# A change to a kernel

A Trainium2 kernel in raw Bass. Each change is traced through the code before it is run; then its result is given, and at the end why.

## The inputs

From the reference program:

~~~python
kernel_name = 'mk_prb_d1_jaxref_r4_2d5e0e'
~~~

The reference program's inputs, by name, type and shape:

~~~text
L0_attn_x: float32 [2, 2048, 512]
L0_attn_Wq: float32 [16, 32, 32]
L0_attn_Wdkv: float32 [16, 128, 32]
L0_attn_Wuk: float32 [16, 128, 32]
L0_attn_Wuv: float32 [16, 128, 32]
L0_attn_ln_g: float32 [16, 128]
L0_attn_ln_b: float32 [16, 128]
L0_attn_Wo_h: float32 [16, 32, 32]
L0_attn_Wo: float32 [512, 512]
L0_attn_bo: float32 [512]
L0_ffn_gate_w: float32 [512, 8]
L0_ffn_gate_b: float32 [8]
L0_ffn_expert_w: float32 [8, 512, 512]
L0_ffn_expert_b: float32 [8, 512]
~~~

## The kernel

This version passes the check below. Parts that the changes do not touch are left out, as marked.

~~~python
import numpy as np
import concourse.bass as bass
from concourse import mybir
from contextlib import ExitStack
def layer_kernel(nc, x, Wq, Wdkv, Wuk, Wuv, ln_g, ln_b, Wo_h, Wo, bo,
                 gate_w, gate_b, expert_w, expert_b, out):
    f32, f16, u32, i32 = mybir.dt.float32, mybir.dt.float16, mybir.dt.uint32, mybir.dt.int32
    ALU, ACT, AX = mybir.AluOpType, mybir.ActivationFunctionType, mybir.AxisListType.X
    ds = bass.ds
    B, S, E = x.shape
    H, L, HD = Wdkv.shape
    NE = gate_w.shape[1]
    P = 128
    KB = E // P
    HK = P // HD
    CH = 512
    CT = CH // P
    NC = S // CH
    ST = S // P
    BH = B * H
# ... lines 21 to 24 left out
    NT = B * ST
# ... lines 26 to 38 left out
    with ctx:
        def sb(name, shape, dt):
            return ctx.enter_context(nc.sbuf_tensor(name, shape, dt))
# ... lines 42 to 45 left out
        w_hi = sb("w_hi", [P, NE, KB * E], f16)
        w_lo = sb("w_lo", [P, NE, KB * E], f16)
        eb_bc = sb("eb_bc", [P, NE, E], f32)
        comb_hl = sb("comb_hl", [P, 2, KB, E], f16)
        bo_bc = sb("bo_bc", [P, E], f32)
# ... lines 51 to 57 stand in the diff
        eps = sb("eps", [P, 1], f32)
        ws_col = sb("ws_col", [P, 1], f32)
        deny = sb("deny", [P, P], f16)
        later = sb("later", [P, P], f16)
        iota = sb("iota", [P, PT], f32)
        chosen = sb("chosen", [P, TOP, NT, NE], f16)
        place = sb("place", [P, TOP, NT], u32)
        place_at = sb("place_at", [P, TOP, NT], u32)
        expert_of = sb("expert_of", [P, PT], i32)
        upper = sb("upper", [P, P], f16)
# ... lines 68 to 72 left out
        x_g0 = sb("x_g0", [P, 2 * E], f16)
        def carve(arena):
            at = [0]
            def take(n, dt=f32):
# ... lines 77 to 79 left out
                assert at[0] <= arena.shape[1], at[0]
                return a if dt == f32 else a.bitcast(dt)
            return take
        t0 = carve(arena1)
        t0(2 * CT * E)
        wdkv = t0(H * HD)
        wuk = t0(H * HD)
        wuv = t0(H * HD)
        wc = t0(H * HD)
# ... lines 89 to 94 stand in the diff
        b_t = t0(H)
        center = t0(P)
        bdo = t0(KB * P).rearrange("p (k c) -> p k c", k=KB)
        wo_raw = t0(4 * E).rearrange("p (n c) -> p n c", n=4)
# ... lines 99 to 106 stand in the diff
        x16 = tA(CT * 2 * E, f16).rearrange("p (t z c) -> p t z c", t=CT, z=2)
        xT = [tA(2 * KB * P, f16).rearrange("p (z k c) -> p z k c", z=2, k=KB) for _ in range(2)]
# ... lines 109 to 122 stand in the diff
        idxf = sb("idxf", [P, CT, 8], f32)
        attn = arena1[:, :].rearrange("p (t g d) -> p t g d", t=ST, g=BH)
        tB = carve(arena2)
        probs = [tB(2 * CH) for _ in range(4)]
        q_st = [tB(S, f16) for _ in range(2)]
        k_st = [tB(S, f16) for _ in range(2)]
        v_sb = [tB(ST * V1).rearrange("p (j f) -> p j f", j=ST) for _ in range(2)]
        ot = [tB(CH) for _ in range(2)]
# ... lines 131 to 150 left out
        xg_T = [tD(2 * KB * P, f16).rearrange("p (z k c) -> p z k c", z=2, k=KB) for _ in range(2)]
        y_sb = [tD(E) for _ in range(2)]
        xc = [tD(E) for _ in range(B)]
        o16 = [tD(2 * E, f16).rearrange("p (z c) -> p z c", z=2) for _ in range(B)]
        oT = [tD(2 * KB * P, f16).rearrange("p (z k c) -> p z k c", z=2, k=KB) for _ in range(B)]
        acc = [tD(E) for _ in range(B)]
        y_g = [[tD(E) for _ in range(TOP)] for _ in range(B)]
        x_g = [x_g0[:, :]] + [y_g[q // 2][q % 2].bitcast(f16) for q in range(1, AHEAD_G)]
        PS = ctx.enter_context(nc.psum_tensor("PS", [P, 8, CH], f32))
# ... lines 160 to 167 stand in the diff
            "counted cnt_ps cnt_done placed dveR id_zero id_done ids_in "
            "cur_done xg_in0 xg_in1 xg_in2 xg_in3 gt_ps gT_done z_ps half_done y_done y_st0 y_st1 "
            "xc_in0 xc_in1 o_hi_done o_lo_done otp_ps oT_done proj_ps yg_in0 yg_in1 gather_at acc_done out_done0 out_done1 dveE dve_z"
        ).split()}
        def linker(engine, semaphore, base=0):
            n = [0]
            def link(ins):
                n[0] += 1
                ins.then_inc(semaphore, 1)
                engine.wait_ge(semaphore, count(base + n[0]))
            return link, n
# ... lines 179 to 181 left out
        def count(n):
            return n + START
        def start(engine, part):
            for semaphore in [s[name] for name in s if name not in FROM_ZERO][part::5]:
                engine.sem_inc(semaphore, START)
# ... lines 187 to 192 left out
        block = ctx.enter_context(nc.Block())
        x_v = x.rearrange("b (g p) d -> b p g d", p=P)
        q_v = q_dram.rearrange("z (b k r) s -> z b r k s", b=B, k=KB)
# ... lines 196 to 202 stand in the diff
        def ahead_tile(i, p, o, more):
            q = p + o
            if q < 0 or (q >= PER_IT and not more):
                return None
            ii = i + q // PER_IT
            q %= PER_IT
            return ii * PER_IT + q, q // CT, q % CT, ii
        def run_tiles(engine, step):
            for p in range(-ROWS_AHEAD, 0):
# ... lines 212 to 217 left out
        QUERIES_AHEAD, TURN_AHEAD, ROWS_AHEAD = 2, 3, 4
# ... lines 219 to 230 left out
        UNITS = head_units()
        NU = len(UNITS)
        LAST = {max(k for k, un in enumerate(UNITS) if un[0] == c): c for c in range(NC)}
        FIRST = {min(k for k, un in enumerate(UNITS) if un[0] == c): c for c in range(NC)}
        PIECES = [(i, p, min(CH, P * (i + 1) - CH * p)) for i in range(ST) for p in range(i // CT + 1)]
        NP_ = len(PIECES)
        PV_LAG = 2
# ... lines 238 to 243 stand in the diff
        ND = len(DIAG)
        def parts(k):
            c, j, (wa, wb), off, _m = UNITS[k]
            return [(0, wa), (1, wb)] if off == CH else [(0, off + wb)]
        EXPS_TO = [sum(len(parts(q)) for q in range(k + 1)) for k in range(NU)]
        NX = EXPS_TO[-1]
        S2_RING, S1_RING = 3, 3
        assert NX % S2_RING == 0
        def exps(it, kk):
            u, k = divmod(kk, NU)
# ... lines 254 to 267 left out
        def _(sp):
            start(sp, 0)
            sp.dma_start(wdkv.rearrange("p (h d) -> p h d", h=H), Wdkv.rearrange("h l d -> l h d")).then_inc(s["w_in"], 16)
            sp.dma_start(wuk.rearrange("p (h d) -> p h d", h=H), Wuk.rearrange("h l d -> l h d")).then_inc(s["w_in"], 16)
            sp.dma_start(wuv.rearrange("p (h d) -> p h d", h=H), Wuv.rearrange("h l d -> l h d")).then_inc(s["w_in"], 16)
            sp.wait_ge(s["zeroed"], count(1))
            for j in range(HK):
                r = slice(HD * j, HD * (j + 1))
                sp.dma_start(bdq[r, :, r], Wq.rearrange("(k j) i o -> j i k o", j=HK)[j]).then_inc(s["wqo_in"], 16)
                sp.dma_start(bdo[r, :, r], Wo_h.rearrange("(k j) e d -> j e k d", j=HK)[j]).then_inc(s["wqo_in"], 16)
# ... lines 278 to 289 stand in the diff
                    sp.wait_ge(s["xn_done"], count(n + 1))
                    sp.dma_start(x_in[u], x_v[u][:, ds((ii + 1) * CT, CT), :]).then_inc(s[f"x_in{u}"], 16)
                at = ahead_tile(i, p, 0, more)
                if at and at[2] % 2:
                    n, u, tl, ii = at
                    h = tl // 2
                    sp.wait_ge(s["kl_done"], count(n + 1))
                    for z, a in enumerate((k_hi, k_lo)):
                        sp.dma_start(k_v[z][u][:, :, ds(ii * CH + h * 2 * P, 2 * P)],
                                     a[:, :, h * 2 * P:(h + 1) * 2 * P]).then_inc(s[f"k_out{h}"], 16)
                    if tl == CT - 1:
                        sp.wait_ge(s["v_done"], count(n + 1))
# ... lines 302 to 304 left out
                if at and at[2] % 2:
                    n, u, tl, ii = at
                    h = tl // 2
                    sp.wait_ge(s["xl_done"], count(n + 1))
                    sp.dma_start(xn_v[u][:, ds(ii * CT + h * 2, 2), :],
                                 x16[:, h * 2:h * 2 + 2].rearrange("p t z c -> p t (z c)")).then_inc(s[f"x_out{h}"], 16)
                at = ahead_tile(i, p, QUERIES_AHEAD, more)
                if at and at[2] % 2:
                    n, u, tl, ii = at
                    h = tl // 2
                    sp.wait_ge(s["ql_done"], count(n + 1))
# ... lines 316 to 319 left out
            wait_stored(sp)
            def load_head(bh, u):
                for st, dram, order in ((q_st[u], q_dram, (0, 0, 1)), (k_st[u], k_dram, (0, 1, 0))):
                    for g, z in enumerate(order):
                        sp.dma_start(st[HD * g:HD * (g + 1), :], dram[z][ds(bh * HD, HD), :]).then_inc(s[f"ld{u}"], 16)
                sp.dma_start(v_sb[u], v_dram[ds(bh, 1), :, :, :].rearrange("o r j f -> (o r) j f")).then_inc(s[f"ld{u}"], 16)
            def max_row(sh, w, c):
                sp.wait_ge(s["mx_done"], count(sh * NC + c + 1))
                sp.sem_inc(s["row_at"], 1)
                for b in range(P // TR):
                    sp.dma_start(q_st[w][3 * HD:3 * HD + 1, c * CH:(c + 1) * CH].rearrange("o (r b i) -> o b r i", r=CT, i=TR)[:, b],
                                 mxT[TR * b:TR * b + CT, c, :]).then_inc(s[f"row_in{c}"], 16)
            def head_moves(sh, u, loads, more):
# ... lines 333 to 343 stand in the diff
                max_row(0, 0, c)
            for u in range(2):
                head_moves(u, u, u > 0, True)
            with sp.Fori(1, BH // 2 - 1) as it:
                for u in range(2):
                    head_moves(it * 2 + u, u, True, True)
            head_moves(BH - 2, 0, True, True)
            head_moves(BH - 1, 1, False, False)
            with sp.Fori(0, PT // 2) as i:
                for u in range(2):
                    sp.wait_ge(s["y_done"], count(i * 2 + u + 1))
                    sp.dma_start(y_dram[ds((i * 2 + u) * P, P), :], y_sb[u]).then_inc(s[f"y_st{u}"], 16)
            def residual(i, u):
                sp.dma_start(xc[u], xc_v[u][ds(i, 1), :, :].rearrange("t p d -> (t p) d")).then_inc(s[f"xc_in{u}"], 16)
            def result(i, u):
                sp.wait_ge(s["acc_done"], count(i * B + u + 1))
                sp.dma_start(out_v[u][ds(i, 1), :, :].rearrange("t p d -> (t p) d"), acc[u]).then_inc(s[f"out_done{u}"], 16)
# ... lines 361 to 368 left out
            for w in range(B):
                sp.wait_ge(s[f"out_done{w}"], count(16 * ST))
        @block.gpsimd
        def _(pool):
            g = nc.gpsimd
            start(pool, 1)
            link, _n = linker(pool, s["pool_link"])
# ... lines 376 to 385 left out
            g.sem_inc(s["zeroed"], 1)
            g.iota(iota[:], [[1, PT]], base=0, channel_multiplier=0, allow_small_or_imprecise_dtypes=True)
            g.iota(token_id[:], [[P, NT]], base=0, channel_multiplier=1)
            link(g.memset(zero_ids[:], 0))
            g.affine_select(out=upper[:], in_=upper[:], compare_op=ALU.is_gt, fill=0.0, base=0,
                            pattern=[[1, P]], channel_multiplier=-1)
            for m in (ident, ident16):
                g.affine_select(out=m[:], in_=m[:], compare_op=ALU.not_equal, fill=1.0, base=0,
                                pattern=[[-1, P]], channel_multiplier=1)
            g.affine_select(out=center, in_=center, compare_op=ALU.not_equal, fill=1.0 - 1.0 / L, base=0,
                            pattern=[[-1, P]], channel_multiplier=1)
            g.affine_select(out=deny[:], in_=deny[:], compare_op=ALU.not_equal, fill=FAR, base=0,
# ... lines 398 to 417 stand in the diff
                    pool.wait_ge(s["rs_done"], count(n + 1))
                    pool.wait_ge(s["tr2_ps"], count(n - 1))
                    g.tensor_tensor(xr[tl % 2].rearrange("p (h d) -> p h d", h=H), xn[:, tl, :].rearrange("p (h d) -> p h d", h=H),
                                    rs[tl % 2][:].unsqueeze(2).to_broadcast([P, H, HD]), ALU.mult).then_inc(s["xr_done"], 1)
            assert CT == KB
# ... lines 423 to 431 left out
            def mask(it, kk):
                c, j, _w, off, _m = UNITS[kk % NU]
                pool.wait_ge(s["exp_done"], count(exps(it, kk)))
                pool.sem_inc(s["mask_at"], 1)
                both = probs[kk % 4][:, 0:2 * off].rearrange("p (a s) -> p a s", a=2)
                wm, step = (2 * P, -P) if (c, j) == (0, 0) else (P, 0)
                g.affine_select(out=both[:, :, 0:wm], in_=both[:, :, 0:wm], compare_op=ALU.is_ge, fill=nought, base=0,
                                pattern=[[step, 2], [1, wm]], channel_multiplier=-1).then_inc(s["mask_done"], 1)
            def add_halves(it, q):
                pool.wait_ge(s["turned_done"], count(it * (2 * NC) + q + 1))
                pool.wait_ge(s["norm_done"], count(it * (2 * NC) + q))
                pool.sem_inc(s["sum_at"], 1)
                g.tensor_tensor(whole, turn2[:, q % 2, :, 0], turn2[:, q % 2, :, 1], ALU.add).then_inc(s["sum_done"], 1)
            def norm(it, q):
                u, c = divmod(q, NC)
                pool.wait_ge(s["rden_done"], count(it * (2 * NC) + q + 1))
# ... lines 448 to 455 stand in the diff
                    if 0 <= hk and (hk < 2 * NU or more) and hk % NU in LAST:
                        add_halves(it, (hk // NU) * NC + LAST[hk % NU])
                    hk = kk - NORM_LAG
                    if 0 <= hk and hk % NU in LAST:
                        norm(it, (hk // NU) * NC + LAST[hk % NU])
                    if ids_from is not None and ids_from + n < TOP * NT:
# ... lines 462 to 465 left out
            assert 2 * len(SPAN) >= TOP * NT
            pool.wait_ge(s["id_done"], 16 * TOP * NT)
            pool.dma_start(ids[:], id_dram.rearrange("(p t) o -> p (t o)", p=P)).then_inc(s["ids_in"], 16)
            with pool.Fori(2, BH // 2 - 1) as it:
# ... lines 470 to 475 stand in the diff
                    if first and q == 1:
                        pool.wait_ge(s["norm_done"], count(NC * BH))
                    pool.wait_ge(s["gt_ps"], count(n - AHEAD_G + 1))
                    g.tensor_copy(cur_id[:, q:q + 1], ids[:, ds(n, 1)]).then_inc(s["cur_done"], 1)
                    pool.wait_ge(s["cur_done"], count(n + 1))
                    pool.sem_inc(s["gather_at"], 1)
# ... lines 482 to 489 left out
            with pool.Fori(0, ST) as i:
                for u in range(B):
                    n = i * B + u
                    pool.wait_ge(s["acc_done"], count(n - 1))
                    g.tensor_copy(cur[:, TOP * u:TOP * (u + 1)],
                                  place[:, :, ds(i + u * ST, 1)].rearrange("p k o -> p (k o)")).then_inc(s["cur_done"], 1)
                    pool.wait_ge(s["cur_done"], count(PT + n + 1))
                    pool.sem_inc(s["gather_at"], 1)
# ... lines 498 to 502 left out
        def _(act):
            a = nc.scalar
            start(act, 2)
            with nc.allow_non_contiguous_dma(reason="small per-head vectors, once"):
                act.dma_start(g_t, ln_g.rearrange("h l -> l h")).then_inc(s["g_in"], 16)
                act.dma_start(b_t, ln_b.rearrange("h l -> l h")).then_inc(s["g_in"], 16)
# ... lines 509 to 514 left out
            a.activation(eb_bc[:].rearrange("p e c -> p (e c)"), eb_bc[:].rearrange("p e c -> p (e c)"), ACT.Copy,
                         scale=1.0 / TOP).then_inc(s["eb_done"], 1)
            for k in range(KB):
                act.wait_ge(s["wot_ps"], count(k + 1))
                a.activation(wo_t[:, k, :], PS[:, 6 + k % 2, :], ACT.Copy).then_inc(s["wot_done"], 1)
# ... lines 520 to 528 stand in the diff
                    n, u, tl, ii = at
                    act.wait_ge(s["tr2_ps"], count(n + 1))
                    act.wait_ge(s["vv_ps"], count(n - 1))
                    a.activation(xrT[tl % 2].rearrange("p k c -> p (k c)"), PS[:, 4, :], ACT.Copy).then_inc(s["xrt_done"], 1)
                at = ahead_tile(i, p, ROWS_AHEAD, more)
                if at:
                    n, u, tl, ii = at
                    act.wait_ge(s["xn_done"], count(n + 1))
                    act.wait_ge(s["tp_ps"], count(n - CT + 1))
                    act.wait_ge(s[f"x_out{tl // 2}"], count((ii * B + u) * 16))
                    a.activation(x16[:, tl, 0], xn[:, tl], ACT.Copy).then_inc(s["xh_done"], 1)
                at = ahead_tile(i, p, QUERIES_AHEAD, more)
                if at:
                    n, u, tl, ii = at
                    act.wait_ge(s["q_ps"], count(n + 1))
                    act.wait_ge(s[f"q_out{tl // 2}"], count((ii * B + u) * 32))
                    a.activation(q_hi[:, :, tl * P:(tl + 1) * P], PS[:, 1, :].rearrange("p (k c) -> p k c", k=KB), ACT.Copy,
                                 scale=1.0 / WS).then_inc(s["qh_done"], 1)
                at = ahead_tile(i, p, 0, more)
                if at:
# ... lines 549 to 558 stand in the diff
                                 ACT.Copy).then_inc(s["v_done"], 1)
                at = ahead_tile(i, p, TURN_AHEAD, more)
                if at:
                    n, u, tl, ii = at
                    act.wait_ge(s["tp_ps"], count(n + 1))
                    act.wait_ge(s["g_ps"], count(n - 1))
                    a.activation(xT[tl % 2].rearrange("p z k c -> p (z k c)"), PS[:, 2:4, :].rearrange("p z c -> p (z c)"),
                                 ACT.Copy).then_inc(s["xt_done"], 1)
                at = ahead_tile(i, p, QUERIES_AHEAD, more)
                if at:
                    n, u, tl, ii = at
                    act.wait_ge(s["var_done"], count(n + 1))
                    act.wait_ge(s["rs_done"], count(n - 1))
# ... lines 572 to 579 stand in the diff
                    tk = kk - SUM_LAG
                    if 0 <= tk and (tk < 2 * NU or more) and tk % NU in LAST:
                        q = (tk // NU) * NC + LAST[tk % NU]
                        act.wait_ge(s["tr_ps"], count(it * (2 * NC) + q + 1))
                        act.wait_ge(s["sum_done"], count(it * (2 * NC) + q - 1))
                        a.activation(turn2[:, q % 2], PS[:, 6 + q % 2, :].rearrange("p (t a f) -> p t a f", t=CT, a=2)[:, :, :, 0:V1],
                                     ACT.Copy).then_inc(s["turned_done"], 1)
                    if kk < 2 * NU or more:
                        k = kk % NU
                        act.wait_ge(s["pv_done"], count(it * (2 * NU) + kk - 3))
                        for x, (a_, w) in enumerate(parts(k)):
                            act.wait_ge(s["s2_ps"], count(exps(it, kk) - len(parts(k)) + x + 1))
# ... lines 592 to 594 left out
                    if 0 <= pk and (pk < 2 * NU or more) and pk % NU in LAST:
                        q = (pk // NU) * NC + LAST[pk % NU]
                        act.wait_ge(s["pv_done"], count(it * (2 * NU) + pk + 1))
                        act.wait_ge(s["tr_ps"], count(it * (2 * NC) + q - 1))
                        a.activation(ot[q % 2][0:2 * HD + V1, :], PS[0:2 * HD + V1, 6 + q % 2, :], ACT.Copy).then_inc(s["ot_done"], 1)
# ... lines 600 to 603 left out
            def turned(n, u):
                act.wait_ge(s["gt_ps"], count(n + 1))
                act.wait_ge(s["z_ps"], count(n - 1))
                a.activation(xg_T[u].rearrange("p z k c -> p (z k c)"),
                             PS[:, 4 + 2 * u:6 + 2 * u, :].rearrange("p z c -> p (z c)"), ACT.Copy).then_inc(s["gT_done"], 1)
# ... lines 609 to 611 left out
            def first_piece(i, u):
                n = i * B + u
                act.wait_ge(s["otp_ps"], count(n - 1))
                a.activation(o16[u][:, 0].rearrange("p (h d) -> p h d", h=H),
                             attn[:, ds(i, 1), u * H:(u + 1) * H, :].rearrange("p t h d -> p (t h) d"),
                             ACT.Copy).then_inc(s["o_hi_done"], 1)
            def turned_heads(n, u):
                act.wait_ge(s["otp_ps"], count(n + 1))
                act.wait_ge(s["proj_ps"], count(n - 1))
                a.activation(oT[u].rearrange("p z k c -> p (z k c)"),
                             PS[:, 4 + 2 * u:6 + 2 * u, :].rearrange("p z c -> p (z c)"), ACT.Copy).then_inc(s["oT_done"], 1)
# ... lines 623 to 631 left out
        def _(dve):
            v = nc.vector
            start(dve, 3)
            link, n0 = linker(dve, s["dve0"])
            def means(u, ii, tiles):
                if 0 in tiles:
                    dve.wait_ge(s[f"x_in{u}"], count((ii + 1) * 16))
                for t in tiles:
                    v.bn_stats(stats[:, t, :], x_in[u][:, t, :])
# ... lines 641 to 655 stand in the diff
            v.tensor_copy(wc, PS[:, 0, :]).then_inc(s["wc_done"], 1)
            dve.wait_ge(s["gate_in"], count(32))
            link(v.tensor_scalar(gw_raw[:], gw_raw[:], WS, None, ALU.mult))
            link(v.tensor_copy(gw_hl[:, :, 0], gw_raw[:]))
            v.tensor_tensor(gw_hl[:, :, 1], gw_raw[:], gw_hl[:, :, 0], ALU.subtract).then_inc(s["gates_done"], 1)
            means(0, 0, range(CT))
            dve.wait_ge(s["fold_ps"], count(1))
            for b, bd, scale in ((2, bdg, WS / L), (1, bdk, 1.0), (3, bdv, 1.0)):
# ... lines 664 to 672 stand in the diff
            link(v.tensor_tensor(gwuk, bdo.rearrange("p k c -> p (k c)"), bv_bc[:], ALU.mult))
            v.reduce_sum(bo_c, gwuk.rearrange("p (k c) -> p k c", k=KB), AX).then_inc(s["boc_done"], 1)
            link(v.tensor_scalar(bdq, bdq, WS, None, ALU.mult))
            v.tensor_copy(bdg_hl[:, 0], bdg)
            link(v.tensor_copy(bdq_hl[:, 0], bdq))
            v.tensor_tensor(bdg_hl[:, 1], bdg, bdg_hl[:, 0], ALU.subtract)
            v.tensor_tensor(bdq_hl[:, 1], bdq, bdq_hl[:, 0], ALU.subtract).then_inc(s["bd_done"], 1)
            dve.wait_ge(s["bias_in"], count(32))
            link(v.tensor_scalar(bo_bc[:], bo_bc[:], 1.0 / TOP, None, ALU.mult))
            dve.wait_ge(s["bob_ps"], count(1))
            v.scalar_tensor_tensor(out=bo_bc[:], in0=PS[:, 2, :], scalar=1.0 / TOP, in1=bo_bc[:],
                                   op0=ALU.mult, op1=ALU.add).then_inc(s["bob_done"], 1)
            for k in range(KB):
                dve.wait_ge(s["comb_hi"], count(k + 1))
                v.scalar_tensor_tensor(out=comb_hl[:, 1, k, :], in0=PS[:, 4 + k, :], scalar=WS, in1=comb_hl[:, 0, k, :],
                                       op0=ALU.mult, op1=ALU.subtract).then_inc(s["comb_done"], 1)
            dve.wait_ge(s["consts"], count(1))
            for u in range(2):
                last = v.memset(v_st[u][:, :, :, HD:V1], 1.0)
# ... lines 692 to 718 stand in the diff
                    dve.wait_ge(s["prod_done"], count(n + 1))
                    v.reduce_sum(var[tl % 2][:], prod.rearrange("p (h d) -> p h d", h=H), AX).then_inc(s["var_done"], 1)
                    dve.wait_ge(s["qh_done"], count(n + 1))
                    v.scalar_tensor_tensor(out=q_lo[:, :, tl * P:(tl + 1) * P], in0=PS[:, 1, :].rearrange("p (k c) -> p k c", k=KB),
                                           scalar=1.0 / WS, in1=q_hi[:, :, tl * P:(tl + 1) * P],
                                           op0=ALU.mult, op1=ALU.subtract).then_inc(s["ql_done"], 1)
                at = ahead_tile(i, p, 0, more)
# ... lines 726 to 736 stand in the diff
                    dve.wait_ge(s["sd_done"], count(n + 1))
                    dve.wait_ge(s["xr_done"], count(n - 1))
                    v.reciprocal(rs[tl % 2][:], sd[tl % 2][:]).then_inc(s["rs_done"], 1)
                if at and at[2] == CT - 1:
                    lnk, cnt = linker(dve, s["dve_gates"], (ii * B + u) * 2)
                    dve.wait_ge(s["g_ps"], count(n + 1))
                    G = PS[:, 7, 0:CT * 2 * NE].rearrange("p (t z e) -> p t z e", t=CT, z=2)
                    lnk(v.scalar_tensor_tensor(out=lg[:], in0=G[:, :, 0, :], scalar=1.0 / WS,
                                               in1=gb_bc[:].unsqueeze(1).to_broadcast([P, CT, NE]), op0=ALU.mult, op1=ALU.add))
                    v.scalar_tensor_tensor(out=lg[:], in0=G[:, :, 1, :], scalar=1.0 / WS, in1=lg[:],
                                           op0=ALU.mult, op1=ALU.add).then_inc(s["lg_done"], 1)
# ... lines 748 to 764 left out
            lnk, cnt = linker(dve, s["dveR"])
# ... lines 766 to 768 left out
            v.tensor_tensor(r_m16.rearrange("p (g e) -> p g e", e=NE), chosen[:, 0], chosen[:, 1], ALU.add).then_inc(s["counted"], 1)
# ... lines 770 to 772 left out
            v.tensor_copy(r_tot.rearrange(eg, e=NE), PS[:, 7, NT * NE:2 * NT * NE].rearrange("p (g e) -> p e g", e=NE)).then_inc(s["cnt_done"], 1)
# ... lines 774 to 790 left out
            for k in range(TOP):
                lnk(v.tensor_tensor(r_tmp.rearrange(ge, e=NE), chosen[:, k], r_slot.rearrange(ge, e=NE), ALU.mult))
                lnk(v.reduce_sum(r_f[:, k * NT:(k + 1) * NT], r_tmp.rearrange(ge, e=NE), AX))
            v.tensor_copy(place[:].rearrange("p k g -> p (k g)"), r_f)
            lnk(v.tensor_copy(r_int, r_f))
            lnk(v.tensor_scalar(r_int2, r_int, P - 1, None, ALU.bitwise_and))
            lnk(v.tensor_copy(r_tmp[:, 0:NT * TOP], r_int2))
            lnk(v.tensor_scalar(r_int2, r_int, 7, None, ALU.arith_shift_right))
            lnk(v.tensor_copy(r_f, r_int2))
            v.scalar_tensor_tensor(out=place_at[:].rearrange("p k g -> p (k g)"), in0=r_tmp[:, 0:NT * TOP], scalar=float(PT),
                                   in1=r_f, op0=ALU.mult, op1=ALU.add)
            for e in range(NE):
# ... lines 803 to 809 stand in the diff
            v.memset(pm[:], LOWEST)
            v.memset(mx16[:], 0.0)
            v.memset(PS[:, 6:8, :], 0.0).then_inc(s["b_zero"], 1)
            dve.wait_ge(s["b_zero"], count(1))
            def piece(sh, n):
                i, p, w = PIECES[n]
                c, r = divmod(i, CT)
                dve.wait_ge(s["s1_ps"], count(sh * NP_ + n + 1))
                v.reduce_max(pm[:, c, r, p:p + 1], PS[:, S1_BANK[n], 0:w], AX).then_inc(s["s1_done"], 1)
                if n in CHUNK_END:
                    lnk, cnt = linker(dve, s["dveM"], (sh * NC + c) * 2)
                    dve.wait_ge(s["s1_done"], count(sh * NP_ + n + 1))
                    lnk(v.reduce_max(mx[:, c, :], pm[:, c, :, :], AX))
                    lnk(v.tensor_scalar(mx16[:, c, 0:CT], mx[:, c, :], 1.0 / MS, None, ALU.mult))
                    dve.wait_ge(s[f"row_in{c}"], count(sh * 16 * (P // TR)))
                    v.transpose(mxT[:, c, :], mx16[:, c, :]).then_inc(s["mx_done"], 1)
            def invert(it, q):
                dve.wait_ge(s["sum_done"], count(it * (2 * NC) + q + 1))
                dve.wait_ge(s["norm_done"], count(it * (2 * NC) + q))
                v.reciprocal(rden[:], whole[:, :, HD:V1]).then_inc(s["rden_done"], 1)
# ... lines 830 to 846 left out
            with dve.Fori(0, PT // 2) as i:
                for u in range(2):
# ... lines 849 to 852 left out
                    v.scalar_tensor_tensor(out=y_sb[u], in0=PS[:, u, :], scalar=1.0 / (WS * TOP),
                                           in1=eb_bc[:, ds(e, 1), :].rearrange("p e c -> p (e c)"),
                                           op0=ALU.mult, op1=ALU.add).then_inc(s["half_done"], 1)
                    dve.wait_ge(s["half_done"], count(n + 1))
                    v.scalar_tensor_tensor(out=y_sb[u], in0=y_sb[u], scalar=0.0, in1=bo_bc[:],
                                           op0=ALU.max, op1=ALU.add).then_inc(s["y_done"], 1)
            def second_piece(i, u):
                n = i * B + u
                dve.wait_ge(s["o_hi_done"], count(n + 1))
                v.tensor_tensor(o16[u][:, 1].rearrange("p (h d) -> p h d", h=H),
                                attn[:, ds(i, 1), u * H:(u + 1) * H, :].rearrange("p t h d -> p (t h) d"),
                                o16[u][:, 0].rearrange("p (h d) -> p h d", h=H), ALU.subtract).then_inc(s["o_lo_done"], 1)
            def sums(i, u):
                n = i * B + u
                lnk, cnt = linker(dve, s["dveE"], n * 2)
# ... lines 868 to 873 left out
                v.tensor_tensor(acc[u], acc[u], y_g[u][1], ALU.add).then_inc(s["acc_done"], 1)
# ... lines 875 to 883 left out
        def _(pe):
            t = nc.tensor
            start(pe, 4)
            pe.wait_ge(s["consts"], count(1))
            pe.wait_ge(s["w_in"], count(48))
# ... lines 889 to 897 stand in the diff
                t.matmul(PS[:, 2, c], wc[:, c], wc[:, c], start=True, stop=True)
                t.matmul(PS[:, 1, c], wc[:, c], gwuk[:, c], start=True, stop=True)
                last = t.matmul(PS[:, 3, c], wc[:, c], gwuv[:, c], start=True, stop=True)
# ... lines 901 to 909 left out
            pe.wait_ge(s["wqo_in"], count(16 * 2 * HK))
# ... lines 911 to 919 left out
            pe.wait_ge(s["bd_done"], count(1))
            def step(i, p, more):
                at = ahead_tile(i, p, 0, more)
                if at:
                    n, u, tl, ii = at
                    pe.wait_ge(s["xr_done"], count(n + 1))
                    pe.wait_ge(s["xrt_done"], count(n))
                    for k in range(KB):
                        last = t.transpose(PS[:, 4, k * P:(k + 1) * P], xr[tl % 2][:, k * P:(k + 1) * P], ident[:])
                    last.then_inc(s["tr2_ps"], 1)
                at = ahead_tile(i, p, QUERIES_AHEAD, more)
                if at:
                    n, u, tl, ii = at
                    pe.wait_ge(s["xt_done"], count(n + 1))
                    pe.wait_ge(s["prod_done"], count(n))
# ... lines 935 to 940 left out
                    last.then_inc(s["y_ps"], 1)
                    pe.wait_ge(s["ql_done"], count(n))
# ... lines 943 to 946 left out
                    last.then_inc(s["q_ps"], 1)
                    if tl == 0:
                        pe.wait_ge(s["lg_done"], count(ii * B + u))
                    for k in range(KB):
                        for z in range(2):
                            last = t.matmul(PS[:, 7, tl * 2 * NE:(tl + 1) * 2 * NE], x_[:, z, k, :],
                                            gw_hl[:, k].rearrange("p y e -> p (y e)"),
                                            start=(k, z) == (0, 0), stop=(k, z) == (KB - 1, 1))
                    last.then_inc(s["g_ps"], 1)
                at = ahead_tile(i, p, 0, more)
                if at:
                    n, u, tl, ii = at
# ... lines 959 to 965 stand in the diff
                        last = t.matmul(PS[:, 6, k * P:(k + 1) * P], xrT[tl % 2][:, k, :], bdv[:, k, :], start=True, stop=True)
                    last.then_inc(s["vv_ps"], 1)
                at = ahead_tile(i, p, TURN_AHEAD, more)
                if at:
                    n, u, tl, ii = at
                    pe.wait_ge(s["xl_done"], count(n + 1))
                    pe.wait_ge(s["xt_done"], count(n))
                    for z in range(2):
                        for k in range(KB):
                            last = t.matmul(PS[:, 2 + z, k * P:(k + 1) * P], x16[:, tl, z, k * P:(k + 1) * P], ident16[:],
                                            start=True, stop=True)
                    last.then_inc(s["tp_ps"], 1)
# ... lines 978 to 980 left out
            t.matmul(PS[:, 7, NT * NE:2 * NT * NE], ones16, r_m16, start=True, stop=True).then_inc(s["cnt_ps"], 1)
# ... lines 982 to 987 left out
            def piece(sh, w, n, first):
                i, p, wd = PIECES[n]
                if not (first and n < S1_RING):
                    pe.wait_ge(s["s1_done"], count(sh * NP_ + n + 1 - S1_BACK[n]))
# ... lines 992 to 997 left out
            def heads(it, more, span):
                for kk in span:
                    u, k = divmod(kk, NU)
                    beside = []
                    if kk < 2 * NU or more:
# ... lines 1003 to 1009 left out
                        for a in range(2):
                            x = 0 if lone else a
                            if a == x:
                                pe.wait_ge(s["exp_done"], count(exps(it, kk) - len(parts(k)) + x + 1 - S2_RING))
# ... lines 1014 to 1054 left out
            heads(BH // 2 - 1, False, SPAN)
            pe.wait_ge(s["norm_done"], count(NC * BH))
            def turn(n, i, q):
                u = q % 2
                pe.wait_ge(s[f"xg_in{q}"], (i + 1) * 16)
                pe.wait_ge(s["gT_done"], count(n - 1))
                for z in range(2):
                    for k in range(KB):
                        last = t.matmul(PS[:, 4 + 2 * u + z, k * P:(k + 1) * P], x_g[q][:, z * E + k * P:z * E + (k + 1) * P],
# ... lines 1064 to 1069 stand in the diff
                    if q < AHEAD_G - 1 or more:
                        turn(n + 1, i + (q + 1) // AHEAD_G, (q + 1) % AHEAD_G)
                    e = pe.value_load(expert_of[0:1, ds(n, 1)], min_val=0, max_val=NE - 1)
# ... lines 1073 to 1075 left out
                    for q_, (k, z, y) in enumerate(terms):
                        w = (w_hi, w_lo)[y]
# ... lines 1078 to 1130 left out
~~~

## The check

Each version is built for the chip and then run in the instruction-level simulator with its race detector on. The run must end, and the outputs must be finite and agree with the reference within bounds. A version can fail by a data race, a semaphore race, a deadlock, NaN or inf, wrong values, a read of memory that it has not written, or a refusal by the build. The simulator fills memory that was never written with NaN and refuses most reads of bytes that still belong to an earlier tile.

## Change 1, to the kernel above

~~~diff
--- before.py
+++ after.py
@@ -51,7 +51,7 @@
         bv_bc = sb("bv_bc", [P, E], f32)
         ident = sb("ident", [P, P], f32)
         ident16 = sb("ident16", [P, P], f16)
-        bk = sb("bk", [P, KB], f32)
+        ones2 = sb("ones2", [HD + 1, P], f16)
         gw_hl = sb("gw_hl", [P, KB, 2, NE], f16)
         gw_raw = sb("gw_raw", [P, KB, NE], f32)
         gb_bc = sb("gb_bc", [P, NE], f32)
@@ -89,6 +89,7 @@
         gwuk = t0(H * HD)
         gwuv = t0(H * HD)
         bwuv = t0(H * HD)
+        bwuk = t0(H * HD)
         ones = t0(P)
         bo_c = t0(KB)
         g_t = t0(H)
@@ -99,8 +100,8 @@
         wo_t = t0(KB * E).rearrange("p (k c) -> p k c", k=KB)
         tA = carve(arena2)
         q_hi, q_lo, k_hi, k_lo = (tA(KB * CH, f16).rearrange("p (k s) -> p k s", k=KB) for _ in range(4))
+        bk_hl = tA(E, f16)
         v_st = [tA(CT * H * V1).rearrange("p (h t f) -> p h t f", t=CT, h=H) for _ in range(2)]
-        stage = [tA(E) for _ in range(2)]
         tA = carve(arena1)
         x_in = [tA(CT * E).rearrange("p (t c) -> p t c", t=CT) for _ in range(2)]
         xn = tA(CT * E).rearrange("p (t c) -> p t c", t=CT)
@@ -109,14 +110,14 @@
         xr = [tA(E) for _ in range(2)]
         xrT = [tA(KB * P).rearrange("p (k c) -> p k c", k=KB) for _ in range(2)]
         prod = tA(E)
-        tA(E + 2 * P + 64)
+        tA(2 * E + 2 * P + 64)
         bdq_hl, bdg_hl = (tA(2 * KB * P, f16).rearrange("p (z k c) -> p z k c", z=2, k=KB) for _ in range(2))
         bdq, bdk, bdg, bdv = (tA(KB * P).rearrange("p (k c) -> p k c", k=KB) for _ in range(4))
         var, sd, rs = ([sb(f"{name}{u}", [P, H], f32) for u in range(2)] for name in ("var", "sd", "rs"))
         stats = sb("stats", [P, CT, 6], f32)
-        mv = sb("mv", [P, CT, 2], f32)
+        mv = sb("mv", [P, 2, CT, 2], f32)
         sd4 = sb("sd4", [P, CT], f32)
-        rs4 = sb("rs4", [P, CT], f32)
+        rs4 = sb("rs4", [P, 2, CT], f32)
         lg = sb("lg", [P, CT, NE], f32)
         top8 = sb("top8", [P, CT, 8], f32)
         idx8 = sb("idx8", [P, CT, 8], u32)
@@ -160,8 +161,8 @@
         s = {n: sem(n) for n in (
             "eb_done w_in wqo_in g_in wo_in gate_in bias_in boc_done bob_ps bob_done zeroed consts wc_ps wc_done gw_done fold_ps fold_done bk_ps bk_done bv_ps bv_done "
             "wot_ps wot_done comb_ps comb_hi comb_done gates_done dve0 "
-            "bd_done x_in0 x_in1 stage_in0 stage_in1 stage_free pool_link mv_done sd4_done xn_done xh_done xl_done tp_ps "
-            "xt_done y_ps q_ps g_ps prod_done var_done sd_done rs_done xr_done tr2_ps xrt_done qh_done ql_done "
+            "bd_done x_in0 x_in1 stage_in scaled stage_free pool_link mv_done sd4_done rs4_done xn_done xh_done xl_done tp_ps "
+            "row_from aggr_at xt_done y_ps q_ps g_ps prod_done var_done sd_done rs_done xr_done tr2_ps xrt_done qh_done ql_done "
             "k_ps kh_done kl_done vv_ps v_done lg_done dve_rows dve_gates x_out0 x_out1 q_out0 q_out1 k_out0 k_out1 v_out0 v_out1 "
             "ld0 ld1 b_zero s1_ps s1_done mx_done row_at row_in0 row_in1 row_in2 row_in3 s2_ps exp_done mask_at mask_done "
             "dveM pv_done ot_done tr_ps turned_done sum_at sum_done rden_done norm_at norm_done "
@@ -196,7 +197,11 @@
         k_v = k_dram.rearrange("z (b k r) s -> z b r k s", b=B, k=KB)
         v_v = v_dram.rearrange("(b h) r j f -> b r h (j f)", b=B)
         xn_v = xn_dram.rearrange("(b g p) d -> b p g d", b=B, p=P)
-        ew_v = expert_w.rearrange("e (k p) o -> p e k o", p=P)
+        ew_v = expert_w.rearrange("e (k p) o -> p (e k) o", p=P)
+        w_hi_v = w_hi[:, :, :].rearrange("p e (k o) -> p (e k) o", k=KB)
+        w_lo_v = w_lo[:, :, :].rearrange("p e (k o) -> p (e k) o", k=KB)
+        stage = x_g0[:, :].bitcast(f32)
+        assert NE * KB == BH
         out_v = out.rearrange("b (t p) d -> b t p d", p=P)
         xc_v = x.rearrange("b (t p) d -> b t p d", p=P)
         PER_IT = B * CT
@@ -238,6 +243,7 @@
         S1_FROM = 8
         SUM_LAG = PV_LAG + 2
         NORM_LAG = PV_LAG + 3
+        SPLIT = (13, 14, 15)
         LEAD = range(NORM_LAG)
         SPAN = range(NORM_LAG, 2 * NU + NORM_LAG)
         DIAG = {k: d for d, k in enumerate(k for k, un in enumerate(UNITS) if un[4])}
@@ -278,12 +284,6 @@
             for u in range(B):
                 sp.dma_start(x_in[u], x_v[u][:, 0:CT, :]).then_inc(s[f"x_in{u}"], 16)
             def step(i, p, more):
-                at = ahead_tile(i, p, 1, more)
-                if at:
-                    n, u, tl, ii = at
-                    sp.wait_ge(s["stage_free"], count(n - 1))
-                    sp.dma_start(stage[tl % 2], ew_v[:, ds(ii * B + u, 1), tl, :].rearrange("p e o -> p (e o)")
-                                 ).then_inc(s[f"stage_in{tl % 2}"], 16)
                 at = ahead_tile(i, p, ROWS_AHEAD - 1, more)
                 if at and at[2] == CT - 1 and more:
                     n, u, tl, ii = at
@@ -333,11 +333,12 @@
                 if loads:
                     sp.wait_ge(s["pv_done"], count(NU * sh))
                     load_head(sh + 1, 1 - u)
+                sp.wait_ge(s["stage_free"], count(sh))
+                sp.dma_start(stage, ew_v[:, ds(sh, 1), :].rearrange("p n o -> p (n o)")).then_inc(s["stage_in"], 16)
                 max_row(sh, u, 3)
                 if more:
                     for c in range(NC - 1):
                         max_row(sh + 1, 1 - u, c)
-            sp.wait_ge(s["stage_free"], count(NT))
             load_head(0, 0)
             load_head(1, 1)
             for c in range(NC - 1):
@@ -398,20 +399,18 @@
                             pattern=[[-1, P]], channel_multiplier=1)
             g.affine_select(out=later[:], in_=later[:], compare_op=ALU.is_ge, fill=-FAR, base=0,
                             pattern=[[-1, P]], channel_multiplier=1).then_inc(s["consts"], 1)
-            base = _n[0]
             def step(i, p, more):
-                at = ahead_tile(i, p, 0, more)
-                if at:
-                    n, u, tl, ii = at
-                    lnk, cnt = linker(pool, s["pool_link"], n + base)
-                    w = stage[tl % 2]
-                    pool.wait_ge(s[f"stage_in{tl % 2}"], count((ii * (PER_IT // 2) + u * (CT // 2) + tl // 2 + 1) * 16))
-                    hi = w_hi[:, ds(ii * B + u, 1), tl * E:(tl + 1) * E].rearrange("p e c -> p (e c)")
-                    lo = w_lo[:, ds(ii * B + u, 1), tl * E:(tl + 1) * E].rearrange("p e c -> p (e c)")
-                    g.tensor_tensor(hi, w, ws_col[:].to_broadcast([P, E]), ALU.mult)
-                    lnk(g.tensor_tensor(w, w, ws_col[:].to_broadcast([P, E]), ALU.mult))
-                    g.tensor_tensor(lo, w, hi, ALU.subtract).then_inc(s["stage_free"], 1)
-                    assert cnt[0] == 1
+                at = ahead_tile(i, p, ROWS_AHEAD, more)
+                if at:
+                    n, u, tl, ii = at
+                    if tl == 0:
+                        pool.wait_ge(s["rs4_done"], count(ii * B + u + 1))
+                    pool.wait_ge(s["xr_done"], count(n - CT + 1))
+                    pool.sem_inc(s["row_from"], 1)
+                    g.tensor_scalar(xn[:, tl, :], x_in[u][:, tl, :], mv[:, u, tl, 0:1], rs4[:, u, tl:tl + 1],
+                                    ALU.subtract, ALU.mult).then_inc(s["xn_done"], 1)
+                    pool.wait_ge(s["xh_done"], count(n + 1))
+                    g.tensor_tensor(x16[:, tl, 1], xn[:, tl], x16[:, tl, 0], ALU.subtract).then_inc(s["xl_done"], 1)
                 at = ahead_tile(i, p, QUERIES_AHEAD, more)
                 if at:
                     n, u, tl, ii = at
@@ -448,8 +447,22 @@
                 pool.sem_inc(s["norm_at"], 1)
                 g.tensor_tensor(attn[:, CT * c:CT * (c + 1), ds(it * 2 + u, 1), :].rearrange("p t o d -> p t (o d)"),
                                 whole[:, :, 0:HD], rden[:].to_broadcast([P, CT, HD]), ALU.mult).then_inc(s["norm_done"], 1)
+            def split(it, kk):
+                u, k = divmod(kk, NU)
+                n = it * 2 + u
+                hi, lo = (w[:, ds(n, 1), :].rearrange("p n o -> p (n o)") for w in (w_hi_v, w_lo_v))
+                if k == SPLIT[0]:
+                    pool.wait_ge(s["stage_in"], count((n + 1) * 16))
+                    g.tensor_tensor(hi, stage, ws_col[:].to_broadcast([P, E]), ALU.mult)
+                if k == SPLIT[1]:
+                    g.tensor_tensor(stage, stage, ws_col[:].to_broadcast([P, E]), ALU.mult).then_inc(s["scaled"], 1)
+                if k == SPLIT[2]:
+                    pool.wait_ge(s["scaled"], count(n + 1))
+                    g.tensor_tensor(lo, stage, hi, ALU.subtract).then_inc(s["stage_free"], 1)
             def heads(it, more, span, ids_from):
                 for n, kk in enumerate(span):
+                    if kk < 2 * NU and kk % NU in SPLIT:
+                        split(it, kk)
                     if (kk < 2 * NU or more) and kk % NU in DIAG:
                         mask(it, kk)
                     hk = kk - SUM_LAG
@@ -470,6 +483,7 @@
                 heads(it, True, SPAN, None)
             heads(BH // 2 - 1, False, SPAN, None)
             pool.wait_ge(s["ids_in"], 16)
+            pool.wait_ge(s["stage_free"], count(BH))
             def gathers(i, first):
                 for q in range(AHEAD_G):
                     n = i * AHEAD_G + q
@@ -520,9 +534,9 @@
             for k in range(KB):
                 act.wait_ge(s["comb_ps"], count(k + 1))
                 a.activation(comb_hl[:, 0, k, :], PS[:, 4 + k, :], ACT.Copy, scale=WS).then_inc(s["comb_hi"], 1)
-            def spread(chunk):
+            def spread(chunk, u):
                 act.wait_ge(s["mv_done"], count(chunk + 1))
-                a.activation(sd4[:], mv[:, :, 1], ACT.Sqrt, bias=eps[:]).then_inc(s["sd4_done"], 1)
+                a.activation(sd4[:], mv[:, u, :, 1], ACT.Sqrt, bias=eps[:]).then_inc(s["sd4_done"], 1)
             def step(i, p, more):
                 at = ahead_tile(i, p, 0, more)
                 if at:
@@ -549,10 +563,8 @@
                     n, u, tl, ii = at
                     act.wait_ge(s["k_ps"], count(n + 1))
                     act.wait_ge(s[f"k_out{tl // 2}"], count((ii * B + u) * 32))
-                    for k in range(KB):
-                        last = a.activation(k_hi[:, k, tl * P:(tl + 1) * P], PS[:, 5, k * P:(k + 1) * P], ACT.Identity,
-                                            bias=bk[:, k:k + 1])
-                    last.then_inc(s["kh_done"], 1)
+                    a.activation(k_hi[:, :, tl * P:(tl + 1) * P], PS[:, 5, :].rearrange("p (k c) -> p k c", k=KB),
+                                 ACT.Copy).then_inc(s["kh_done"], 1)
                     act.wait_ge(s["vv_ps"], count(n + 1))
                     act.wait_ge(s[f"v_out{u}"], count(ii * 16))
                     a.activation(v_st[u][:, :, tl, 0:HD], PS[:, 6, :].rearrange("p (h d) -> p h d", h=H),
@@ -572,8 +584,8 @@
                     a.activation(sd[tl % 2][:], var[tl % 2][:], ACT.Sqrt, bias=eps[:], scale=1.0 / WS).then_inc(s["sd_done"], 1)
                 at = ahead_tile(i, p, ROWS_AHEAD + 1, more)
                 if at and at[2] == 0:
-                    spread(at[3] * B + at[1])
-            spread(0)
+                    spread(at[3] * B + at[1], at[1])
+            spread(0, 0)
             run_tiles(act, step)
             def heads(it, more, span):
                 for kk in span:
@@ -641,15 +653,17 @@
                 if CT - 1 not in tiles:
                     return
                 v.drain()
+                dve.wait_ge(s["xn_done"], count((ii * B + u - 1) * CT))
+                dve.sem_inc(s["aggr_at"], 1)
                 for t in range(CT):
-                    last = v.bn_aggr(mv[:, t, :], stats[:, t, :])
+                    last = v.bn_aggr(mv[:, u, t, :], stats[:, t, :])
                 last.then_inc(s["mv_done"], 1)
             dve.wait_ge(s["g_in"], count(32))
             dve.wait_ge(s["w_in"], count(48))
             def per_head(t):
                 return t.rearrange("p (h d) -> p h d", h=H)
             v.memset(ones, 1.0)
-            for w, vec, r in ((wuk, g_t, gwuk), (wuv, g_t, gwuv), (wuv, b_t, bwuv)):
+            for w, vec, r in ((wuk, g_t, gwuk), (wuv, g_t, gwuv), (wuv, b_t, bwuv), (wuk, b_t, bwuk)):
                 last = v.tensor_tensor(per_head(r), per_head(w), vec.unsqueeze(2).to_broadcast([P, H, HD]), ALU.mult)
             last.then_inc(s["gw_done"], 1)
             dve.wait_ge(s["wc_ps"], count(1))
@@ -664,9 +678,11 @@
                 for j in range(HK):
                     r = slice(HD * j, HD * (j + 1))
                     v.tensor_scalar(bd[r, :, r], PS[r, b, :].rearrange("p (k c) -> p k c", k=KB)[:, :, r], scale, None, ALU.mult)
-            for j in range(HK):
-                r = slice(HD * j, HD * (j + 1))
-                v.tensor_copy(bk[r, :], PS[r, 4, 0:H].rearrange("p (k j) -> p k j", k=KB)[:, :, j])
+            link(v.tensor_copy(bk_hl[0:HD + 1, :], PS[0:HD + 1, 4, :]))
+            link(v.tensor_tensor(bk_hl[HD:HD + 1, :], PS[HD:HD + 1, 4, :], bk_hl[HD:HD + 1, :], ALU.subtract))
+            link(v.memset(ones2[:], 0.0))
+            for r in (0, HD):
+                v.memset(ones2[r:r + 1, :], 1.0)
             v.tensor_copy(bv_bc[:], PS[:, 5, :]).then_inc(s["fold_done"], 1)
             dve.wait_ge(s["wqo_in"], count(16 * 2 * HK))
             dve.wait_ge(s["fold_done"], count(1))
@@ -692,27 +708,16 @@
             link(last)
             def step(i, p, more):
                 at = ahead_tile(i, p, ROWS_AHEAD, more)
-                if at:
-                    n, u, tl, ii = at
-                    chunk = ii * B + u
-                    if tl == 0:
-                        lnk, cnt = linker(dve, s["dve_rows"], chunk)
-                        dve.wait_ge(s["sd4_done"], count(chunk + 1))
-                        lnk(v.reciprocal(rs4[:], sd4[:]))
-                    dve.wait_ge(s["xr_done"], count(n - CT + 1))
-                    v.tensor_scalar(xn[:, tl, :], x_in[u][:, tl, :], mv[:, tl, 0:1], rs4[:, tl:tl + 1],
-                                    ALU.subtract, ALU.mult).then_inc(s["xn_done"], 1)
+                if at and at[2] == 0:
+                    n, u, tl, ii = at
+                    dve.wait_ge(s["sd4_done"], count(ii * B + u + 1))
+                    v.reciprocal(rs4[:, u, :], sd4[:]).then_inc(s["rs4_done"], 1)
                 at = ahead_tile(i, p, QUERIES_AHEAD, more)
                 if at:
                     n, u, tl, ii = at
                     dve.wait_ge(s["y_ps"], count(n + 1))
                     dve.wait_ge(s["sd_done"], count(n - 1))
                     v.tensor_tensor(prod, PS[:, 0, :], xn[:, tl, :], ALU.mult).then_inc(s["prod_done"], 1)
-                at = ahead_tile(i, p, ROWS_AHEAD, more)
-                if at:
-                    n, u, tl, ii = at
-                    dve.wait_ge(s["xh_done"], count(n + 1))
-                    v.tensor_tensor(x16[:, tl, 1], xn[:, tl], x16[:, tl, 0], ALU.subtract).then_inc(s["xl_done"], 1)
                 at = ahead_tile(i, p, QUERIES_AHEAD, more)
                 if at:
                     n, u, tl, ii = at
@@ -726,11 +731,9 @@
                 if at:
                     n, u, tl, ii = at
                     dve.wait_ge(s["kh_done"], count(n + 1))
-                    for k in range(KB):
-                        c = slice(tl * P, (tl + 1) * P)
-                        last = v.scalar_tensor_tensor(out=k_lo[:, k, c], in0=PS[:, 5, k * P:(k + 1) * P], scalar=bk[:, k:k + 1],
-                                                      in1=k_hi[:, k, c], op0=ALU.add, op1=ALU.subtract)
-                    last.then_inc(s["kl_done"], 1)
+                    c = slice(tl * P, (tl + 1) * P)
+                    v.tensor_tensor(k_lo[:, :, c], PS[:, 5, :].rearrange("p (k c) -> p k c", k=KB), k_hi[:, :, c],
+                                    ALU.subtract).then_inc(s["kl_done"], 1)
                 at = ahead_tile(i, p, QUERIES_AHEAD, more)
                 if at:
                     n, u, tl, ii = at
@@ -803,7 +806,6 @@
                 lnk(v.scalar_tensor_tensor(out=r_exp, in0=iota[:], scalar=r_cum[:, e:e + 1], in1=r_exp,
                                            op0=ALU.is_ge, op1=ALU.add))
             v.tensor_scalar(expert_of[:], r_exp, float(NE - 1), None, ALU.min).then_inc(s["placed"], 1)
-            dve.wait_ge(s["stage_free"], count(NT))
             wait_stored(dve)
             for w in range(2):
                 v.memset(k_st[w][3 * HD:3 * HD + 1, :].bitcast(f32), float(np.full(2, -MS, np.float16).view(np.float32)[0]))
@@ -889,9 +891,7 @@
             t.matmul(PS[:, 0, :], center, wdkv, start=True, stop=True).then_inc(s["wc_ps"], 1)
             pe.wait_ge(s["gw_done"], count(1))
             t.matmul(PS[:, 5, :], ones, bwuv, start=True, stop=True)
-            for k in range(KB):
-                c = slice(P * k, P * (k + 1))
-                t.matmul(PS[:, 4, HK * k:HK * (k + 1)], wuk[:, c], b_t[:, HK * k:HK * (k + 1)], start=True, stop=True)
+            t.matmul(PS[:, 4, :], ones, bwuk, start=True, stop=True)
             pe.wait_ge(s["wc_done"], count(1))
             for k in range(KB):
                 c = slice(P * k, P * (k + 1))
@@ -959,7 +959,9 @@
                     pe.wait_ge(s["xrt_done"], count(n + 1))
                     pe.wait_ge(s["kl_done"], count(n))
                     for k in range(KB):
-                        last = t.matmul(PS[:, 5, k * P:(k + 1) * P], bdk[:, k, :], xrT[tl % 2][:, k, :], start=True, stop=True)
+                        t.matmul(PS[:, 5, k * P:(k + 1) * P], bdk[:, k, :], xrT[tl % 2][:, k, :], start=True, stop=False)
+                        last = t.matmul(PS[:, 5, k * P:(k + 1) * P], bk_hl[0:HD + 1, k * P:(k + 1) * P], ones2[0:HD + 1, :],
+                                        start=False, stop=True)
                     last.then_inc(s["k_ps"], 1)
                     pe.wait_ge(s["v_done"], count(n))
                     for k in range(KB):
@@ -1064,6 +1066,7 @@
                                         ident16[:], start=True, stop=True)
                 last.then_inc(s["gt_ps"], 1)
             pairs = ((0, 0), (1, 0), (0, 1))
+            pe.wait_ge(s["stage_free"], count(BH))
             def experts(i, more):
                 for q in range(AHEAD_G):
                     n, u = i * AHEAD_G + q, q % 2
~~~

### Trace

1. Hunks in order.
- `bk` goes and `ones2` [33, 128] f16 comes.
- `bwuk` joins `arena1`.
- `bk_hl` joins `arena2`, and `stage[2]` leaves it.
- The pad grows by E, and `mv` and `rs4` gain a `u` axis.
- New semaphores: `stage_in`, `scaled`, `rs4_done`, `row_from`, `aggr_at`.
- `ew_v`, `w_hi_v`, `w_lo_v` are indexed by (e k), and `stage` aliases `x_g0`.
- `SPLIT = (13, 14, 15)`.
- SP: the stage DMA moves into `head_moves`, and the `stage_free` NT wait goes.
- Pool: takes over `xn` and `x16[:, tl, 1]`, gains `split`, waits `stage_free` BH.
- ACT: `spread` takes `u`, and `k_hi` becomes one Copy of bank 5.
- DVE: `xn_done` wait in `means`, writes `bwuk`, `bk_hl`, `ones2`, `rs4[:, u]`, one `k_lo` op, loses its NT wait.
- PE: bank 4 from `ones`, `bwuk`; bias matmul into bank 5; waits `stage_free` BH.

2. Sizes. `wc` fills a 512-column bank and `CT == KB`, so E=512, KB=4. Row `3 * HD` lies below 128 and is the extra row, which points to HD=32, H=16. `row_in0..3` gives NC=4, ST=16. With B=2, BH=32. The old expert index `ii * B + u` ran to 8, so NE=8 and `NE * KB == BH` holds. `x_g0` has 1024 f16, which is 512 f32, one `ew_v` row.

3. Does the grown prologue reach `bdq_hl`? In words: 4096 + 8·512 + 128 + 4 + 16 + 16 + 128 + 512 + 2048 + 2048 = 13092. The `tA` side: 4096 + 2048 + 2048 + 1024 + 1024 + 1024 + 512 = 11776, plus pad 1344 = 13120. That clears 13092. The end is 13120 + 1024 + 2048 = 16192, under the 16384 that `attn` spans. The rounding in `take` is left out. The SBUF total cannot be formed, and growth is about 300 bytes.

4. Key bias values. `gw_done` now rides on the `bwuk` op, and PE waits for it before `matmul(PS[:, 4, :], ones, bwuk)`. Every partition then holds sum over l of wuk·b per feature, the number the old diagonal pick gave. After `fold_ps`, DVE copies rows 0..32 to f16, links, and makes row 32 the remainder, with both inputs at partition 32 and one PSUM input. `ones2` is zeroed, linked, and rows 0 and 32 are set to 1. The matmul gives hi[m] + lo[m] for every token, and rows 1..31 are written finite values times zero.

5. Bank 5 group. For k=1, `start=True` clears the bank's bits and writes columns 128..255, and `start=False` adds on the same columns. The Trainium skill, "PSUM — Partial Sum Buffer", states that the clear touches bits and leaves data, so block 0, already closed, survives. The bias matmul has K=33 from partition 0, so it uses no second row position. On f32 and f16 matmuls in one group the Trainium skill does not say. PE reads `bk_hl` and `ones2` after `bd_done`, a later instruction in the DVE's strict FIFO. ACT reads after `k_ps`, DVE after `kh_done`, and PE rewrites after `kl_done` n. The wait before bank 4 is rewritten for `comb` is left out.

6. First Pool write of `xn`, words 4096..6143, over `wdkv` to `wc`. It waits `rs4_done` 1, raised in DVE's `step`, after DVE's waits on `fold_ps`, `bob_ps` and `comb_hi`. The old tenants have been consumed by then.

7. Reuse of `mv` and `rs4`. Chunk 2 (u=0) waits `xn_done` (2-1)·4 = 4, which covers tiles 0..3 of chunk 0, the last readers. Chunk 7 waits 24, the end of chunk 5. `rs4[:, u]` is written after `sd4_done`, which follows `mv_done`, which follows that wait. Chunk 0 waits `count(-4)`, and START is left out. The calls of `means` in the loop are also left out.

8. Reuse of `xn[:, tl]` and `x16`. Tile 4 waits `xr_done` 1. That `xr` follows `rs_done`, `prod`, `y_ps`, `xt_done`, `tp_ps` and so `xl_done` of tile 0, which covers all four readers. The low half waits `xh_done` n+1, and ACT raises it only after `tp_ps` n-3 and `x_out`. SP reloads `x_in` after `xn_done`, which descends from `bn_stats` through `mv_done`. The two pointer scalars are both f32 in SBUF.

9. A cycle in step p? Pool's `xn(p+4)` needs `xr(p)` from its own step p-2 and the first op of DVE's step p. ACT's `xh(p+4)` needs that `xn`. PE's `tp(p+3)` needs `xl` from Pool's step p-1. Pool's `xr(p+2)` needs `rs(p+2)`, which needs ACT's `sd`, and nothing ahead of `sd` needs `xr(p+2)`. The `means` wait names tiles a chunk old. Every wait points backwards.

10. Does `split` run all three parts? `assert 2 * len(SPAN) >= TOP * NT` gives 4·NU ≥ 64 for TOP=2, so NU ≥ 16 and k=15 exists. `SPAN` starts at 5 and `kk < 2 * NU` admits u=0 and 1 once each. Trips 2..15 are printed and the calls for trips 0 and 1 are left out. Sixteen trips give 32 increments of `stage_free`, matching `count(BH)` and the 32 `head_moves` calls.

11. Stage handshake. For sh=0, SP waits `count(0)` and loads, and Pool waits 16. For sh=7, SP waits `stage_free` 7 and Pool waits 128. For sh=31 the values are 31 and 512. One DMA is in flight at a time, so `stage_in` is unambiguous. SP reaches DMA sh after `pv_done` NU·sh, which needs masks of head sh-1, and Pool issues those before split sh.

12. Inside `split`. `hi` reads `stage`, and the next part overwrites it with no semaphore between. The Trainium skill, "TensorE: Matmul & The Clock Gate", gives GPSIMD as strict FIFO per Q7 core, and each core keeps its own partitions in all three ops. `lo` waits `scaled` n+1, which completes after `hi`. The gather into `x_g0` and PE's weight reads both sit behind `stage_free` 32.

13. Removed NT waits. They guarded the old `stage`. `bk_hl` occupies words 4096..4351, under `q_st[0]`. `load_head(0, 0)` follows `wait_stored(sp)`, and the last key store follows `kl_done`, hence the last `k_ps`. The body of `wait_stored` and the placement of the `r_*` buffers are left out. `v_st` ends at 4352 + 2·2112 = 8576 for V1=33, inside the old 9344.

14. No printed line yields a fault. The riskiest new access is the DMA into `stage` over `x_g0`, closed by `sp.wait_ge(s["stage_free"], count(sh))` and `pool.wait_ge(s["stage_free"], count(BH))`. The remaining doubt is a refusal by the build over SBUF space, the mixed-dtype group or `count(-4)`. The version should pass.

Verdict before the run: it passes the check (chance of passing: 68 in 100).

### Result

The version passed the check. It also gave the right result on a Trainium2 chip.

## Why change 1 passed

A near version failed with a data race:

~~~text
RaceCondition: Single-core race (core 0)
WRITE(ones2) without proper synchronization with prior op WRITE(ones2) which is DVE instruction #32, but this WRITE is only synchronized with DVE instructions through #31.
Prior Instruction I-3219 : DVE Memset wait:S[dve0]>=8 out=[dt.uint32@ones2_set:[[64, 33], [1, 64]]] mode=Const constant=0 
Current Instruction I-3220 : DVE Memset out=[dt.float16@ones2_set:[[128, 1], [1, 128]]] mode=Const constant=15360 
~~~

From that version to this one:

~~~diff
--- before.py
+++ after.py
@@ -163,5 +163,5 @@
             "wot_ps wot_done comb_ps comb_hi comb_done gates_done dve0 "
             "bd_done x_in0 x_in1 stage_in scaled stage_free pool_link mv_done sd4_done rs4_done xn_done xh_done xl_done tp_ps "
-            "row_from xt_done y_ps q_ps g_ps prod_done var_done sd_done rs_done xr_done tr2_ps xrt_done qh_done ql_done "
+            "row_from aggr_at xt_done y_ps q_ps g_ps prod_done var_done sd_done rs_done xr_done tr2_ps xrt_done qh_done ql_done "
             "k_ps kh_done kl_done vv_ps v_done lg_done dve_rows dve_gates x_out0 x_out1 q_out0 q_out1 k_out0 k_out1 v_out0 v_out1 "
             "ld0 ld1 b_zero s1_ps s1_done mx_done row_at row_in0 row_in1 row_in2 row_in3 s2_ps exp_done mask_at mask_done "
@@ -655,4 +655,5 @@
                 v.drain()
                 dve.wait_ge(s["xn_done"], count((ii * B + u - 1) * CT))
+                dve.sem_inc(s["aggr_at"], 1)
                 for t in range(CT):
                     last = v.bn_aggr(mv[:, u, t, :], stats[:, t, :])
@@ -680,5 +681,5 @@
             link(v.tensor_copy(bk_hl[0:HD + 1, :], PS[0:HD + 1, 4, :]))
             link(v.tensor_tensor(bk_hl[HD:HD + 1, :], PS[HD:HD + 1, 4, :], bk_hl[HD:HD + 1, :], ALU.subtract))
-            v.memset(ones2[:], 0.0)
+            link(v.memset(ones2[:], 0.0))
             for r in (0, HD):
                 v.memset(ones2[r:r + 1, :], 1.0)
~~~

The easiest place to break was the new DVE prologue that fills `ones2`. It writes the same bytes twice from one engine: `v.memset(ones2[:], 0.0)` over all 33 partitions, then `v.memset(ones2[r:r + 1, :], 1.0)` for r = 0 and `HD`. The `link(...)` around the zero memset keeps it right: it increments `dve0` on completion and makes DVE wait for that count before the next instruction.

The near version lacked that `link`. It also lacked the `aggr_at` increment in `means`, which does not touch `ones2` and which the message does not name. Its message names the pair: I-3219, the zero memset over 33 partitions (issued as uint32, 64 words each), and I-3220, the memset of constant 15360, which is f16 1.0, on one partition. The second write was synchronized only through DVE instruction #31, while the first is #32.

The deciding rule comes from the message: for the race detector, two overlapping writes on VectorE need a wait or an explicit drain between them, and queue order does not count. The Trainium skill, "VectorE: DVE Perf Modes", measures stale data for a same-engine read after write and does not say that a write after write lands out of order. Harm on a chip from the unlinked form is not run. The two memsets of 1.0 need no link between them, since rows 0 and 32 are disjoint.

The trace in hindsight. One sentence of step 11 is false for the last head: `head_moves(BH - 1, 1, False, False)` has `loads` false, so SP issues DMA 31 without the `pv_done` wait. That removes a wait and adds no cycle, and `stage_free` 31 still guards the DMA. Step 4 decided it: "`ones2` is zeroed, linked", though step 14 ranked the `stage` DMA as riskier. The result settles the doubts over SBUF space, the f32 and f16 group in bank 5 and `count(-4)`. Step 12 closed the `hi` read against the overwrite of `stage` on per-core FIFO order alone; the race detector reported nothing there and the chip run was right, but neither shows that the race detector counts that order. Steps 2, 3, 5, 7, 10 and 13 rested partly on left-out lines, and V1=33 and TOP=2 were inferred.

To carry over. When a raw Bass change fills a buffer with a whole-tile memset and then overwrites part of it on VectorE, check that a semaphore increment and wait, or an explicit drain, stand between the two writes, because the race detector does not accept queue order for them.
